# A change to a kernel

A Trainium2 kernel in raw Bass. Each change is traced through the code before it is run; then its result is given, and at the end why.

## The inputs

From the reference program:

~~~python
kernel_name = 'mk_flamingo_gated_d1_seqx_r2_4d47ee'
~~~

The reference program's inputs, by name, type and shape:

~~~text
x: float32 [32, 224, 512]
ctx_1024: float32 [32, 750, 512]
g_xattn: float32 [1]
g_ffn: float32 [1]
L0_xattn_Wq: float32 [512, 512]
L0_xattn_bq: float32 [512]
L0_xattn_Wk: float32 [512, 512]
L0_xattn_bk: float32 [512]
L0_xattn_Wv: float32 [512, 512]
L0_xattn_bv: float32 [512]
L0_xattn_Wo: float32 [512, 512]
L0_xattn_bo: float32 [512]
L0_ffn_Wc: float32 [512, 32, 4]
L0_ffn_bc: float32 [32, 4]
L0_ffn_W1: float32 [32, 4, 512, 32]
L0_ffn_b1: float32 [32, 4, 32]
L0_ffn_W2: float32 [32, 4, 512, 32]
L0_ffn_b2: float32 [32, 4, 512]
~~~

## The kernel

This version passes the check below. Parts that the changes do not touch are left out, as marked.

~~~python
import concourse.bass as bass
from concourse import mybir
from contextlib import ExitStack
import numpy as np
F32 = mybir.dt.float32
F32R = mybir.dt.float32r
F16 = mybir.dt.float16
ALU = mybir.AluOpType
ACT = mybir.ActivationFunctionType
AX = mybir.AxisListType
P = 128
BANK = 512
EPS = 1e-5
UP = 256.0
TIE = 1e-6
def ev(index, per, k=0):
    return per * index + k + 1
class Shapes:
    def __init__(self, x, ctx, wc, w1):
        self.B, self.Q, self.C = x.shape
        self.K = ctx.shape[1]
        self.G, self.S = wc.shape[1:]
        self.ES = self.G * self.S
        self.F = w1.shape[3]
        self.DT = self.C // P
        self.QT = [(0, P), (P, self.Q - P)]
# ... lines 27 to 31 left out
def wait_apart(eng, sem, value, passed):
    eng.wait_ge(sem, value)
    eng.sem_inc(passed, 1)
def attention_and_routing(nc, sh, a, scratch, permT_all):
    B, Q, C, K, DT, KP, KC, QT = sh.B, sh.Q, sh.C, sh.K, sh.DT, sh.KP, sh.KC, sh.QT
    G, NB, ES = sh.G, sh.NB, sh.ES
    SCALE = float(C) ** -0.5
# ... lines 39 to 42 left out
    with ExitStack() as es:
        def sb(name, shape, dt=F32):
            return es.enter_context(nc.sbuf_tensor(name, shape, dt))
        def sem(name):
            return es.enter_context(nc.semaphore(name))
        qkH, qkL = (sb(f"w_qk{h}", [P, DT, C], F32R) for h in "HL")
        woH, woL = (sb(f"w_o{h}", [P, DT, C], F32R) for h in "HL")
        wvoH, wvoL = (sb(f"w_vo{h}", [P, DT, C], F32R) for h in "HL")
        qk_bias = sb("qk_bias", [P, DT])
        key_bias_row = sb("key_bias_row", [P, C])
        key_bias_const = sb("key_bias_const", [P, 1])
        out_bias_row = sb("out_bias_row", [P, C])
        gate = sb("gate", [P, 1])
        wc = sb("wc", [P, DT, ES])
        bc = sb("bc", [P, 1])
        tie = sb("tie", [P, NB, G])
        ident = sb("ident", [P, P])
        minus_half = sb("minus_half", [P, 2])
        mv1, mv2 = (sb(f"mean_var{n}", [P, 2, 2]) for n in (1, 2))
        ctx_raw = [sb(f"ctx_raw{p}", [KP, KC, C]) for p in range(2)]
        x = [sb(f"x{p}", [P, 2, C]) for p in range(2)]
        xn = sb("xn", [P, 2, C])
# ... lines 65 to 70 stand in the diff
        def load_xn(sp, b):
            for q, (q0, n) in enumerate(QT):
# ... lines 73 to 78 stand in the diff
                    return ws.enter_context(nc.sbuf_tensor(name, shape, dt))
# ... lines 80 to 94 stand in the diff
                turned = wsem("wo_turned")
                turned_copied = wsem("wo_turned_copied")
                product = wsem("product_ready")
                split_high, split_low = wsem("weight_high_made"), wsem("weight_low_made")
                high = wsem("high_half_made")
                low = wsem("low_half_made")
                rows = wsem("row_ready")
                rows_out = wsem("row_copied")
                gate_done = wsem("gate_done")
                summed = wsem("bias_summed")
# ... lines 105 to 111 stand in the diff
                                sp.dma_start(cols[:, n, :], a[f"L0_xattn_{name}"].rearrange("(t p) -> p t", p=P)).then_inc(small, 16)
                        sp.dma_start(bo_row[:, :], a["L0_xattn_bo"].rearrange("(o c) -> o c", o=1).broadcast_to([P, C])).then_inc(small, 16)
                        sp.dma_start(g_raw[:, :], a["g_xattn"].rearrange("(o c) -> o c", o=1).broadcast_to([P, 1])).then_inc(small, 16)
                        sp.dma_start(wc[:, :, :], a["L0_ffn_Wc"].rearrange("(t p) e s -> p t (e s)", p=P)).then_inc(small, 16)
                        with nc.allow_non_contiguous_dma(reason="a bias as a column"):
                            sp.dma_start(bc[:, :], a["L0_ffn_bc"].rearrange("e (s o) -> (e s) o", o=1)).then_inc(small, 16)
                        load_xn(sp, 0)
                        load_ctx(sp, 0, 0)
                        load_x(sp, 0, 0)
                        load_ctx(sp, 1, 1)
                        load_x(sp, 1, 1)
                    @block.gpsimd
                    def _(pool):
                        pool.memset(ident[:, :], 0.0).then_inc(iota, 1)
                        pool.memset(minus_half[:, :], -0.5).then_inc(iota, 1)
                        pool.wait_ge(iota, 2)
                        pool.affine_select(out=ident[:, :], in_=ident[:, :], compare_op=ALU.not_equal, fill=1.0,
                                           base=0, pattern=[[-1, P]], channel_multiplier=1).then_inc(iota, 1)
                        for mv in (mv1, mv2):
                            pool.memset(mv[:, :, :], 0.0).then_inc(iota, 1)
# ... lines 132 to 137 stand in the diff
                            (lh, ll), (rh, rl) = lhs, rhs
# ... lines 139 to 145 stand in the diff
                            mm.then_inc(product, 1)
                        for t in range(DT):
                            product_of(4 + t, split["Wq"], split["Wk"], t)
                        pe.wait_ge(iota, 3)
                        pe.wait_ge(loaded["Wo"], 16)
                        for t in range(DT):
                            for o in range(DT):
                                mm = pe.transpose(ps[:, t, o * P:(o + 1) * P], raw["Wo"][:, o, t * P:(t + 1) * P], ident[:, :])
                            mm.then_inc(turned, 1)
                        pe.wait_ge(wide_made, 2)
                        pe.wait_ge(low, DT)
                        for h in range(DT):
                            mm = pe.matmul(ps[:, 5, :], wide[:, 1, h, :], raw["Wq"][:, h, :], start=(h == 0), stop=(h == DT - 1))
                        mm.then_inc(rows, 1)
                        for t in range(DT):
                            for h in range(DT):
                                mm = pe.matmul(ps[:, 6, t:t + 1], raw["Wk"][:, h, t * P:(t + 1) * P], cols[:, 0, h:h + 1],
                                               start=(h == 0), stop=(h == DT - 1))
                        mm.then_inc(rows, 1)
                        for h in range(DT):
                            mm = pe.matmul(ps[:, 7, 0:1], wide[:, 1, h, :], cols[:, 0, h:h + 1], start=(h == 0), stop=(h == DT - 1))
                        mm.then_inc(rows, 1)
                        pe.wait_ge(turned_copied, DT)
                        for h in range(DT):
                            mm = pe.matmul(ps[:, 4, :], wide[:, 0, h, :], woT[:, h, :], start=(h == 0), stop=(h == DT - 1))
                        mm.then_inc(rows, 1)
                        pe.wait_ge(split_low, 3 * DT)
                        pe.wait_ge(low, 2 * DT)
                        for t in range(DT):
# ... lines 175 to 191 stand in the diff
                        for t in range(DT):
                            act.wait_ge(turned, t + 1)
                            act.activation(woH[:, t, :], ps[:, t, :], ACT.Copy).then_inc(high, 1)
# ... lines 195 to 211 stand in the diff
                        product_lows(qkH, qkL, 0, 4)
                        for t in range(DT):
                            dve.wait_ge(high, DT + t + 1)
                            dve.tensor_copy(woT[:, t, :], ps[:, t, :]).then_inc(turned_copied, 1)
                            dve.wait_ge(turned_copied, t + 1)
                            dve.tensor_tensor(woL[:, t, :], woT[:, t, :], woH[:, t, :].bitcast(F32), ALU.subtract).then_inc(low, 1)
                        dve.wait_ge(rows, 4)
                        dve.tensor_tensor(out_bias_row[:, :], ps[:, 4, :], bo_row[:, :], ALU.add).then_inc(summed, 1)
                        dve.wait_ge(summed, 1)
                        dve.wait_ge(gate_done, 1)
                        dve.tensor_scalar(out_bias_row[:, :], out_bias_row[:, :], gate[:, :], None, ALU.mult).then_inc(rows_out, 1)
# ... lines 223 to 228 stand in the diff
        ctxTH, ctxTL = (sb(f"ctxT{h}", [P, DT, K], F32R) for h in "HL")
        xnTH, xnTL = (sb(f"xnT{h}", [P, DT, Q], F32R) for h in "HL")
        atH, atL = (sb(f"at{h}", [P, DT, Q], F32R) for h in "HL")
        probs = sb("probs", [P, 2, K])
        pTH, pTL = (sb(f"probsT{h}", [KP, KC, Q], F32R) for h in "HL")
        oTH, oTL = (sb(f"oT{h}", [P, DT, Q], F32R) for h in "HL")
        xn2 = sb("xn2", [P, 2, C])
        dot_junk = sb("dot_junk", [P, C], F16)
# ... lines 237 to 245 stand in the diff
        total = sb("prob_sum", [P, 2])
        share = sb("gate_over_sum", [P, 2, 2])
        best = sb("best_logit", [P, NB])
        ps = es.enter_context(nc.psum_tensor("ps", [P, 8 * BANK], F32))
        x_out = [sem(f"x_out{p}") for p in range(2)]
        halves_out = sem("halves_out")
        ctxT_ready, ctxT_high, ctxT_low = sem("ctxT_ready"), sem("ctxT_high"), sem("ctxT_low")
        xnT_ready, xnT_high, xnT_low = sem("xnT_ready"), sem("xnT_high"), sem("xnT_low")
        at_ready, at_high, at_low = sem("at_ready"), sem("at_high"), sem("at_low")
        scores_ready, probs_ready = sem("scores_ready"), sem("probs_ready")
        pT_ready, pT_high, pT_low = sem("pT_ready"), sem("pT_high"), sem("pT_low")
        oT_ready, oT_high, oT_low = sem("oT_ready"), sem("oT_high"), sem("oT_low")
        direct_ready, direct_added = sem("direct_ready"), sem("direct_added")
        attended_ready, attended_added = sem("attended_ready"), sem("attended_added")
# ... lines 260 to 270 stand in the diff
        best_found, perm_ready = sem("best_found"), sem("perm_ready")
        def by_part(v):
            return v.rearrange("n (p t) -> n t p", t=DT)
        def bank(n, rows=P, cols=BANK):
            return ps[0:rows, n * BANK:n * BANK + cols]
        FILLS = ([("xnT", n, 1) for n in range(2)] + [("xn2T", n, -1) for n in range(2)] + [("pT", n, 0) for n in range(3)]
                 + [("ctxT", 0, 1), ("logits", 0, -1)] + [("ctxT", n, 1) for n in range(1, 8)])
        FREED = {"xn2T": (xn2T_copied, 2), "ctxT": (ctxT_low, 8), "logits": (logits_read, 1), "pT": (pT_low, 3), "xnT": (xnT_low, 2)}
        def ring(kind, n):
            at = next(f for f, (k, m, _) in enumerate(FILLS) if (k, m) == (kind, n))
            return at, 4 + at % 4
        def exists(step, batch_off):
            if not isinstance(step, int):
                return True
            return 0 <= step + batch_off < B
        def wait_ring(pe, step, kind, n):
            at, _ = ring(kind, n)
            back = 0
            while True:
                at -= 4
                if at < 0:
                    at, back = at + len(FILLS), back + 1
                k, m, off = FILLS[at]
                if isinstance(step, int) and step - back < -1:
                    return
                if not isinstance(step, int) or exists(step - back, off):
                    freed, per = FREED[k]
# ... lines 298 to 304 stand in the diff
                one(1, 1)
            pairs = max((B - 4) // 2, 0)
            if pairs:
                with eng.Fori(1, 1 + pairs) as m:
                    one(2 * m, 0)
                    one(2 * m + 1, 1)
            for s in range(2 + 2 * pairs, B - 1):
                one(s, s % 2)
            one(B - 1, (B - 1) % 2)
            one(B, B % 2)
        def flags(s):
            if not isinstance(s, int):
                return True, True, True, True
            return s >= 1, 0 <= s < B, 0 <= s + 1 < B, s + 2 < B
        def ctx_arrived(b, par):
            return 8 * (b - par) + 16
        def x_arrived(b, par):
            return 16 * (b - par) + 32
        def score_view(q):
            n = QT[q][1]
# ... lines 325 to 327 left out
        with nc.Block() as block:
            @block.sync
            def _(sp):
                def one(s, par):
                    tail, now, nxt, after = flags(s)
                    if tail:
                        t = s - 1
                        o = 1 - par
                        for q, (q0, n) in enumerate(QT):
                            sp.wait_ge(attended_added, ev(t, 2, q))
                            sp.dma_start(scratch["x2"][t, q0:q0 + n, :], x[o][0:n, q, :]).then_inc(x_out[o], 16)
                    if now and after:
                        sp.wait_ge(ctxT_ready, ev(s, 8, 7))
                        sp.wait_ge(ctx_low, ev(s, KC, KC - 1))
                        load_ctx(sp, s + 2, par)
                    if tail and nxt:
                        sp.wait_ge(x_out[o], 16 * (t - o) + 32)
                        sp.wait_ge(xn2_ready, ev(t, 2, 1))
                        load_x(sp, s + 1, o)
                    if tail:
                        for q, (q0, n) in enumerate(QT):
                            sp.wait_ge(half_low, ev(t, 2, q))
                            sp.dma_start(scratch["halves"][t, q0:q0 + n], halves[0:n, q, :, :, :]).then_inc(halves_out, 16)
                    if nxt and after:
                        sp.wait_ge(xnT_ready, ev(s + 1, 2, 1))
                        sp.wait_ge(keydot, ev(s + 1, 2, 1))
                        load_xn(sp, s + 2)
                    if isinstance(s, int) and s == B:
                        for o in range(2):
                            sp.wait_ge(x_out[o], 32 * (B // 2 if B % 2 == 0 else (B + 1 - o) // 2))
                        sp.wait_ge(halves_out, 32 * B)
                steps(sp, one)
            @block.gpsimd
# ... lines 361 to 380 stand in the diff
                            pool.tensor_tensor(ctxL[:, c, :], ctx_raw[1 - par][:, c, :], ctxH[:, c, :].bitcast(F32),
                                               ALU.subtract).then_inc(ctx_low, 1)
                steps(pool, one)
            @block.scalar
            def _(act):
                def one(s, par):
                    tail, now, nxt, _ = flags(s)
                    t, f = s - 1, s + 1
                    def exps(q):
                        n = QT[q][1]
                        act.wait_ge(shift_ready, ev(s, 2, q))
                        if not isinstance(s, int) or s >= 1:
                            act.wait_ge(pT_ready, ev(s - 1, 3, 2))
                        act.activation(probs[0:n, q, :].rearrange("p (a b) -> p a b", b=KH), score_view(q),
                                       ACT.Exp, bias=shift[0:n, q, 1:2], scale=SCALE,
                                       accum_out=total[0:n, q:q + 1]).then_inc(probs_ready, 1)
                    def high_pair(dst, kind, b, per, n, ready, done, rows=P):
                        act.wait_ge(ready, ev(b, per, n))
                        _, bk = ring(kind, n)
                        act.activation(dst[:, 2 * n:2 * n + 2, :], bank(bk, rows, 2 * Q).rearrange("p (a q) -> p a q", a=2),
                                       ACT.Copy).then_inc(done, 1)
# ... lines 402 to 406 left out
                    def ctxT_highs(ns):
                        for n in ns:
                            act.wait_ge(ctxT_ready, ev(f, 8, n))
                            _, bk = ring("ctxT", n)
                            act.activation(ctxTH[:, n // 2, n % 2 * KH:n % 2 * KH + KH], bank(bk, P, KH), ACT.Copy).then_inc(ctxT_high, 1)
                    def oT_highs(h):
                        act.wait_ge(oT_ready, ev(s, 2, h))
                        act.activation(oTH[:, 2 * h:2 * h + 2, :], bank(2 + h, P, 2 * Q).rearrange("p (a q) -> p a q", a=2),
                                       ACT.Copy).then_inc(oT_high, 1)
# ... lines 416 to 422 left out
                    if tail:
                        if not isinstance(s, int) or t >= 1:
                            act.wait_ge(halves_out, 32 * t)
                        for q, (_, n) in enumerate(QT):
                            act.wait_ge(xn2_ready, ev(t, 2, q))
                            act.activation(halves[0:n, q, :, 0, :], by_part(xn2[0:n, q, :]), ACT.Copy, scale=UP).then_inc(half_high, 1)
# ... lines 429 to 454 left out
                    if nxt:
                        act.wait_ge(ctx_in[1 - par], ctx_arrived(f, 1 - par))
                        for c in range(KC):
                            act.activation(ctxH[:, c, :], ctx_raw[1 - par][:, c, :], ACT.Copy).then_inc(ctx_high, 1)
                steps(act, one)
            @block.vector
            def _(dve):
                def one(s, par):
# ... lines 463 to 465 left out
                    if tail:
                        for q, (_, n) in enumerate(QT):
# ... lines 468 to 470 left out
                            dve.scalar_tensor_tensor(xt[0:n, q, :], bank(2 + q, n), share[0:n, q, 1:2], xt[0:n, q, :],
                                                     ALU.mult, ALU.add).then_inc(attended_added, 1)
                            dve.wait_ge(attended_added, ev(t, 2, q))
                            dve.bn_stats(st2[0:n, q, :], xt[0:n, q, :]).then_inc(stats2, 1)
                        for q, (_, n) in enumerate(QT):
                            wait_apart(dve, stats2, ev(t, 2, q), passed_dve)
                            dve.bn_aggr(mv2[0:n, q, :], st2[0:n, q, :]).then_inc(meanvar2, 1)
                    def maxes(q):
                        n = QT[q][1]
# ... lines 480 to 483 left out
                        dve.tensor_scalar(shift[0:n, q, 0:1], top[0:n, q:q + 1], kb[0:n, q, 1:2], -SCALE, ALU.add, ALU.mult).then_inc(shift_part, 1)
                        dve.wait_ge(shift_part, ev(s, 2, q))
                        dve.scalar_tensor_tensor(shift[0:n, q, 1:2], kb[0:n, q, 1:2], SCALE, shift[0:n, q, 0:1],
                                                 ALU.mult, ALU.add).then_inc(shift_ready, 1)
                    def low_pair(lo, hi, kind, b, per, n, high, done, rows=P):
# ... lines 489 to 491 left out
                        dve.tensor_tensor(lo[:, at, :], bank(bk, rows, 2 * Q).rearrange("p (a q) -> p a q", a=2),
                                          hi[:, at, :].bitcast(F32), ALU.subtract).then_inc(done, 1)
                    def at_lows(h):
                        dve.wait_ge(at_high, ev(f, 4, 2 * h + 1))
                        for m in (2 * h, 2 * h + 1):
                            ins = dve.scalar_tensor_tensor(atL[:, m, :], bank(h)[:, m % 2 * Q:m % 2 * Q + Q], qk_bias[:, m:m + 1],
                                                           atH[:, m, :].bitcast(F32), ALU.add, ALU.subtract)
                        ins.then_inc(at_low, 1)
                    def ctxT_lows(ns):
                        for n in ns:
# ... lines 502 to 504 left out
                            dve.tensor_tensor(ctxTL[:, n // 2, at], bank(bk, P, KH), ctxTH[:, n // 2, at].bitcast(F32),
                                              ALU.subtract).then_inc(ctxT_low, 1)
                    def oT_lows(h):
                        dve.wait_ge(oT_high, ev(s, 2, h))
                        at = slice(2 * h, 2 * h + 2)
                        dve.tensor_tensor(oTL[:, at, :], bank(2 + h, P, 2 * Q).rearrange("p (a q) -> p a q", a=2),
                                          oTH[:, at, :].bitcast(F32), ALU.subtract).then_inc(oT_low, 1)
                    def add_direct(q):
                        n = QT[q][1]
                        dve.wait_ge(direct_ready, ev(f, 2, q))
                        dve.wait_ge(bias_added, ev(f, 2, q))
                        dve.scalar_tensor_tensor(xf[0:n, q, :], bank(q, n), gate[0:n, :], xf[0:n, q, :],
                                                 ALU.mult, ALU.add).then_inc(direct_added, 1)
                    if now:
                        maxes(0)
                    if tail:
                        dve.wait_ge(rstd2, ev(t, 1))
# ... lines 522 to 524 left out
                        for q, (_, n) in enumerate(QT):
                            dve.tensor_scalar(xn2[0:n, q, :], xt[0:n, q, :], mv2[0:n, q, 0:1], rs2[0:n, q:q + 1],
                                              ALU.subtract, ALU.mult).then_inc(xn2_ready, 1)
# ... lines 528 to 530 left out
                    if tail:
                        for q, (_, n) in enumerate(QT):
                            dve.wait_ge(half_high, ev(t, 2, q))
                            dve.wait_ge(xn2_ready, ev(t, 2, q))
                            dve.scalar_tensor_tensor(halves[0:n, q, :, 1, :], by_part(xn2[0:n, q, :]), UP, halves[0:n, q, :, 0, :],
                                                     ALU.mult, ALU.subtract).then_inc(half_low, 1)
                    if now:
                        maxes(1)
                    if nxt:
                        at_lows(0)
                        for q, (_, n) in enumerate(QT):
                            dve.wait_ge(xn_ready, ev(f, 2, q))
                            if q:
                                dve.wait_ge(keydot, ev(f, 2, q - 1))
                            dve.tensor_tensor_reduce(out=dot_junk[0:n, :], in0=xn[0:n, q, :], in1=key_bias_row[0:n, :],
                                                     scale=1.0, scalar=0.0, op0=ALU.mult, op1=ALU.add,
                                                     accum_out=kb[0:n, q, 0:1]).then_inc(keydot, 1)
                        at_lows(1)
                        for q, (_, n) in enumerate(QT):
                            dve.wait_ge(keydot, ev(f, 2, q))
                            dve.tensor_scalar(kb[0:n, q, 1:2], kb[0:n, q, 0:1], key_bias_const[0:n, :], None, ALU.add).then_inc(keybias, 1)
# ... lines 552 to 557 left out
                    if tail:
                        dve.wait_ge(logits_ready, ev(t, 1))
                        _, bk = ring("logits", 0)
                        dve.scalar_tensor_tensor(logits[:, 0, :, :], bank(bk, P, Q).rearrange("p (n t) -> p n t", t=G), bc[:, 0:1],
                                                 tie[:, :, :], ALU.add, ALU.add).then_inc(logits_read, 1)
                        dve.wait_ge(logits_read, ev(t, 1))
                        dve.tensor_reduce(best[:, :], logits[:, 0, :, :], AX.X, ALU.max).then_inc(best_found, 1)
                        dve.wait_ge(best_found, ev(t, 1))
                        dve.tensor_tensor(permT_all[:, bass.ds(t * Q, Q)].rearrange("p (n t) -> p n t", t=G), logits[:, 0, :, :],
                                          best[:, :].unsqueeze(2).broadcast_to([P, NB, G]), ALU.is_equal).then_inc(perm_ready, 1)
                    if nxt:
                        ctxT_lows(range(1, 4))
                    if now:
                        for q, (_, n) in enumerate(QT):
                            dve.wait_ge(probs_ready, ev(s, 2, q))
                            dve.reciprocal(share[0:n, q, 0:1], total[0:n, q:q + 1]).then_inc(recip, 1)
                        for q, (_, n) in enumerate(QT):
                            dve.wait_ge(recip, ev(s, 2, q))
                            dve.tensor_scalar(share[0:n, q, 1:2], share[0:n, q, 0:1], gate[0:n, :], None, ALU.mult).then_inc(share_ready, 1)
                        oT_lows(0)
# ... lines 578 to 596 stand in the diff
            @block.tensor
            def _(pe):
                def three(out, lhs, rhs, first, last):
                    (lh, ll), (rh, rl) = lhs, rhs
                    pe.matmul(out, lh, rl, start=first, stop=False)
                    pe.matmul(out, ll, rh, start=False, stop=False)
                    return pe.matmul(out, lh, rh, start=False, stop=last)
                def ctx_turn(f, s, par, ns):
                    for n in ns:
                        wait_ring(pe, s, "ctxT", n)
                        _, bk = ring("ctxT", n)
                        for j in range(3):
                            c = n % 2 * 3 + j
                            mm = pe.transpose(bank(bk)[:, j * KP:(j + 1) * KP], ctx_raw[1 - par][:, c, n // 2 * P:(n // 2 + 1) * P],
                                              ident[0:KP, 0:KP])
                        mm.then_inc(ctxT_ready, 1)
                def turn_tokens(src, kind, s, done):
                    for h in range(2):
                        wait_ring(pe, s, kind, h)
                        _, bk = ring(kind, h)
                        for d in (2 * h, 2 * h + 1):
                            for q, (q0, n) in enumerate(QT):
# ... lines 619 to 621 left out
                def one(s, par):
                    tail, now, nxt, _ = flags(s)
                    t, f = s - 1, s + 1
                    def scores(q):
                        q0, n = QT[q]
# ... lines 627 to 644 left out
                    def out_tile(bk, q, lhs, rhs, done):
                        q0, n = QT[q]
# ... lines 647 to 654 left out
                    if nxt:
                        pe.wait_ge(xn_ready, ev(f, 2, 1))
                        turn_tokens(xn, "xnT", s, xnT_ready)
# ... lines 658 to 671 left out
                    if now:
                        pe.wait_ge(probs_ready, ev(s, 2, 1))
                        for n in range(3):
                            wait_ring(pe, s, "pT", n)
                            _, bk = ring("pT", n)
                            for j, c in enumerate((2 * n, 2 * n + 1)):
                                for q, (q0, rows) in enumerate(QT):
# ... lines 679 to 719 left out
def experts_up(nc, sh, a, scratch, permT_all):
    ES, F, N, DT, C = sh.ES, sh.F, sh.N, sh.DT, sh.C
# ... lines 722 to 732 left out
    with ExitStack() as es:
        def sb(name, shape, dt=F32):
            return es.enter_context(nc.sbuf_tensor(name, shape, dt))
        def sem(name):
            return es.enter_context(nc.semaphore(name))
# ... lines 738 to 769 left out
        with nc.Block() as block:
# ... lines 771 to 788 left out
                def one(k, par):
                    if not first(k, 1):
                        sp.wait_ge(up_done, ev(k - 2, DT, DT - 1))
                    if not first(k):
                        load_w1(k, par)
                        store(k - 1, 1 - par)
# ... lines 795 to 803 left out
            def _(pool):
# ... lines 805 to 810 left out
                def one(k, par):
                    for f in range(FILLS):
                        if first(k):
                            pool.wait_ge(perm_copied, min((f + 1) * FT, TT))
                        if not first(k, 1):
                            pool.wait_ge(gathered, ev(k - 2, PER, (DT - 1) * FILLS + f))
                        ts = slice(f * FT, (f + 1) * FT)
                        pool.tensor_tensor(pick[par][:, ts, :, :], perm[:, ts, bass.ds(k * EB, EB)].unsqueeze(3).broadcast_to([P, FT, EB, GP]),
                                           pieces[:, :].unsqueeze(1).unsqueeze(1).broadcast_to([P, FT, EB, GP]), ALU.mult).then_inc(pick_made, 1)
                blocks(pool, one)
            def evacuate(eng, which, k, parts):
                for t in parts:
                    for f in range(FILLS):
# ... lines 824 to 831 left out
                        if which == 0:
                            eng.activation(dst, src, ACT.Copy, scale=1.0 / UP).then_inc(moved[0], 1)
                        else:
                            eng.tensor_scalar(dst, src, 1.0 / UP, None, ALU.mult).then_inc(moved[1], 1)
            @block.scalar
            def _(act):
                def one(k, par):
                    evacuate(act, 0, k, range(1))
                    if not first(k):
                        relu(k - 1, 1 - par)
                    evacuate(act, 0, k, range(1, DT))
# ... lines 843 to 860 left out
                def one(k, par):
                    evacuate(dve, 1, k, range(DT))
# ... lines 863 to 907 left out
                def one(k, par):
                    for t in range(DT):
                        gather(k, par, t)
                        if t > 0:
                            up(k, par, t - 1)
                        elif not first(k):
                            up(k - 1, 1 - par, DT - 1)
                blocks(pe, one)
                up(BLKS - 1, 1, DT - 1)
def experts_down(nc, sh, a, scratch, out):
    ES, F, N, DT, C, G = sh.ES, sh.F, sh.N, sh.DT, sh.C, sh.G
# ... lines 919 to 923 left out
    QW = C // 4
    HW = C // 2
# ... lines 926 to 934 left out
    with ExitStack() as es:
        def sb(name, shape, dt=F32):
            return es.enter_context(nc.sbuf_tensor(name, shape, dt))
        def sem(name):
            return es.enter_context(nc.semaphore(name))
        w2T = sb("w2T", [P, NJ, C])
# ... lines 941 to 947 left out
        b2H, b2L = (sb(f"b2{h}", [P, C], F32R) for h in "HL")
# ... lines 949 to 979 left out
        with nc.Block() as block:
# ... lines 981 to 1018 left out
                def one(k):
                    here, before = parts(k)
                    if before:
                        pairs(k - 1, 1)
                    if here and not (known(k) and k + 1 >= NBLK):
                        sp.wait_ge(wide_made, ev(k, FQ, FQ - 1))
                        load_hidden(k + 1)
                        sp.wait_ge(perm_cast, ev(k, 1))
                        load_choices(k + 1)
                    if here:
                        pairs(k, 0)
# ... lines 1030 to 1033 left out
            def _(pool):
                make_masks(nc, pool, pieces, masks)
                pool.wait_ge(masks, 3)
                def one(k):
                    if not parts(k)[0]:
                        return
                    pool.wait_ge(hid_in, 16 * ev(k, 1))
                    for g in range(FQ):
                        if not (known(k) and k == 0):
                            pool.wait_ge(down, ev(k - 1, 4 * FQ, 3 * FQ + g))
                        at = slice(g * JG, (g + 1) * JG)
                        pool.tensor_tensor(wide[:, at, :, :], hid[:, at, :].unsqueeze(2).broadcast_to([P, JG, 4, GB]),
                                           pieces[:, :].unsqueeze(1).unsqueeze(3).broadcast_to([P, JG, 4, GB]), ALU.mult).then_inc(wide_made, 1)
                blocks(pool, one)
            @block.scalar
            def _(act):
# ... lines 1050 to 1052 left out
                act.activation(b2H[:, :], b2, ACT.Copy).then_inc(b2_high, 1)
                def one(k):
                    here, _ = parts(k)
                    if not here:
                        return
                    for q in range(4):
                        for g in range(FQ):
                            act.wait_ge(down, ev(k, 4 * FQ, q * FQ + g))
                            if g == 0 and not (known(k) and k == 0 and q < 2):
                                act.wait_ge(turned, ev(k, 4, q - 2) if q >= 2 else ev(k - 1, 4, q + 2))
                            act.activation(stage[:, q % 2, g * JG:(g + 1) * JG, :], ps[:, g % RING, :].rearrange("p (j d) -> p j d", j=JG),
                                           ACT.Copy).then_inc(staged, 1)
                        if q == 1:
                            act.wait_ge(choices_in, 16 * ev(k, 1))
                            if not (known(k) and k == 0):
                                act.wait_ge(summed, ev(pair(k - 1, 1, PAIRS - 1), 1))
                            act.activation(permR[:, :], choices[:, :], ACT.Copy).then_inc(perm_cast, 1)
                blocks(act, one)
            @block.vector
            def _(dve):
# ... lines 1073 to 1080 left out
                dve.tensor_tensor(b2L[:, :], b2, b2H[:, :].bitcast(F32), ALU.subtract).then_inc(b2_low, 1)
# ... lines 1082 to 1093 left out
                def add(k, h):
                    for i in range(PAIRS):
# ... lines 1096 to 1098 left out
                        dve.scalar_tensor_tensor(xt, sum_bank(i), gate[:, 0:1], xt, ALU.mult, ALU.add).then_inc(added, 1)
                def one(k):
                    here, before = parts(k)
                    if here:
                        turn(k, 0)
                    if before:
                        add(k - 1, 1)
                    if here:
                        turn(k, 1)
                        if known(k) and k == 0:
                            turn_w2(3)
                        turn(k, 2)
                        add(k, 0)
                        turn(k, 3)
# ... lines 1113 to 1151 left out
                def one(k):
                    here, before = parts(k)
                    if here:
                        downs(k, 0)
                    if before:
                        sums(k - 1, 1)
                    if here:
                        downs(k, 1)
                        downs(k, 2)
                        sums(k, 0)
                        downs(k, 3)
                blocks(pe, one)
def flamingo_gated(nc, a, out):
    sh = Shapes(a["x"], a["ctx_1024"], a["L0_ffn_Wc"], a["L0_ffn_W1"])
    scratch = {
        "x2": nc.dram_tensor("x2_scratch", [sh.B, sh.Q, sh.C], F32, kind="Internal").ap(),
# ... lines 1168 to 1192 left out
~~~

## The check

Each version is built for the chip and then run in the instruction-level simulator with its race detector on. The run must end, and the outputs must be finite and agree with the reference within bounds. A version can fail by a data race, a semaphore race, a deadlock, NaN or inf, wrong values, a read of memory that it has not written, or a refusal by the build. The simulator fills memory that was never written with NaN and refuses most reads of bytes that still belong to an earlier tile.

## Change 1, to the kernel above

~~~diff
--- before.py
+++ after.py
@@ -65,6 +65,10 @@
         ctx_in = [sem(f"ctx_in{p}") for p in range(2)]
         x_in = [sem(f"x_in{p}") for p in range(2)]
         xn_in = sem("xn_in")
+        st1 = sb("bn_stats1", [P, 2, 6])
+        ve1, rs1 = sb("var_eps1", [P, 2]), sb("rstd1", [P, 2])
+        stats1, meanvar1, vareps1, rstd1, xn_ready = (sem(n) for n in ("stats1", "meanvar1", "vareps1", "rstd1", "xn_ready"))
+        passed_dve, passed_pool = sem("passed_by_dve"), sem("passed_by_pool")
         def load_x(sp, b, par):
             for q, (q0, n) in enumerate(QT):
                 sp.dma_start(x[par][0:n, q, :], x_d[b, q0:q0 + n, :]).then_inc(x_in[par], 16)
@@ -73,6 +77,23 @@
                 sp.dma_start(xn[0:n, q, :], x_d[b, q0:q0 + n, :]).then_inc(xn_in, 16)
         def load_ctx(sp, b, par):
             sp.dma_start(ctx_raw[par][:, :, :], ctx_v[b]).then_inc(ctx_in[par], 16)
+        def x_stats(dve, b):
+            dve.wait_ge(xn_in, 32 * b + 32)
+            for q, (_, n) in enumerate(QT):
+                dve.bn_stats(st1[0:n, q, :], xn[0:n, q, :]).then_inc(stats1, 1)
+            for q, (_, n) in enumerate(QT):
+                wait_apart(dve, stats1, ev(b, 2, q), passed_dve)
+                dve.bn_aggr(mv1[0:n, q, :], st1[0:n, q, :]).then_inc(meanvar1, 1)
+        def x_normalise(dve, b):
+            dve.wait_ge(rstd1, ev(b, 1))
+            for q, (_, n) in enumerate(QT):
+                dve.tensor_scalar(xn[0:n, q, :], xn[0:n, q, :], mv1[0:n, q, 0:1], rs1[0:n, q:q + 1],
+                                  ALU.subtract, ALU.mult).then_inc(xn_ready, 1)
+        def rstd(pool, b, meanvar, mv, ve, vareps, rs, rs_sem):
+            wait_apart(pool, meanvar, ev(b, 2, 1), passed_pool)
+            pool.tensor_scalar(ve[:, :], mv[:, :, 1], EPS, 1.0, ALU.add, ALU.mult).then_inc(vareps, 1)
+            wait_apart(pool, vareps, ev(b, 1), passed_pool)
+            pool.tensor_tensor(rs[:, :], ve[:, :], minus_half[:, 0:2], ALU.pow).then_inc(rs_sem, 1)
         def weights():
             with ExitStack() as ws:
                 def wb(name, shape, dt=F32):
@@ -80,15 +101,15 @@
                 def wsem(name):
                     return ws.enter_context(nc.semaphore(name))
                 raw = {n: wb(f"raw_{n}", [P, DT, C]) for n in ("Wq", "Wk", "Wv", "Wo")}
-                SPLIT = ("Wq", "Wk", "Wv")
-                split = {n: [wb(f"{n}_{h}", [P, DT, C], F32R) for h in "HL"] for n in SPLIT}
+                split = {n: [wb(f"{n}_{h}", [P, DT, C], F32R) for h in "HL"] for n in ("Wq", "Wk", "Wv")}
                 cols = wb("bias_cols", [P, 3, DT])
                 wide = wb("bias_wide", [P, 2, DT, P])
                 woT = wb("woT", [P, DT, C])
                 bo_row = wb("bo_row", [P, C])
                 g_raw = wb("g_raw", [P, 1])
                 ps = ws.enter_context(nc.psum_tensor("ps_weights", [P, 8, BANK], F32))
-                loaded = {n: wsem(f"{n}_loaded") for n in raw}
+                qk_loaded = [wsem(f"Wq_Wk_loaded{h}") for h in range(DT)]
+                loaded = {n: wsem(f"{n}_loaded") for n in ("Wo", "Wv")}
                 small = wsem("small_loaded")
                 iota = wsem("constants_made")
                 wide_made = wsem("wide_made")
@@ -105,7 +126,10 @@
                 with nc.Block() as block:
                     @block.sync
                     def _(sp):
-                        for n in ("Wq", "Wk", "Wo", "Wv"):
+                        for h in range(DT):
+                            for n in ("Wq", "Wk"):
+                                sp.dma_start(raw[n][:, h, :], a[f"L0_xattn_{n}"][h * P:(h + 1) * P, :]).then_inc(qk_loaded[h], 16)
+                        for n in ("Wo", "Wv"):
                             sp.dma_start(raw[n][:, :, :], a[f"L0_xattn_{n}"].rearrange("(t p) c -> p t c", p=P)).then_inc(loaded[n], 16)
                         for n, name in enumerate(("bq", "bk", "bv")):
                             with nc.allow_non_contiguous_dma(reason="a bias as columns"):
@@ -132,6 +156,7 @@
                         ties = np.linspace(0.0, TIE, G, dtype=np.float32)
                         for t in range(G):
                             pool.memset(tie[:, :, t], float(ties[t])).then_inc(iota, 1)
+                        rstd(pool, 0, meanvar1, mv1, ve1, vareps1, rs1, rstd1)
                     @block.tensor
                     def _(pe):
                         def product_of(bank, lhs, rhs, t):
@@ -139,7 +164,7 @@
                             at = slice(t * P, (t + 1) * P)
                             for h in range(DT):
                                 if lhs is split["Wq"] and t == 0:
-                                    pe.wait_ge(split_low, DT + h + 1)
+                                    pe.wait_ge(split_low, 2 * (h + 1))
                                 pe.matmul(ps[:, bank, :], lh[:, h, at], rl[:, h, :], start=(h == 0), stop=False)
                                 pe.matmul(ps[:, bank, :], ll[:, h, at], rh[:, h, :], start=False, stop=False)
                                 mm = pe.matmul(ps[:, bank, :], lh[:, h, at], rh[:, h, :], start=False, stop=(h == DT - 1))
@@ -175,17 +200,17 @@
                             product_of(t, split["Wv"], (woH, woL), t)
                     @block.scalar
                     def _(act):
-                        def highs(name):
-                            act.wait_ge(loaded[name], 16)
-                            for t in range(DT):
-                                act.activation(split[name][0][:, t, :], raw[name][:, t, :], ACT.Copy).then_inc(split_high, 1)
                         def product_highs(dst, first, bank):
                             for t in range(DT):
                                 act.wait_ge(product, first + t + 1)
                                 act.activation(dst[:, t, :], ps[:, bank + t, :], ACT.Copy).then_inc(high, 1)
-                        highs("Wq")
-                        highs("Wk")
-                        highs("Wv")
+                        for h in range(DT):
+                            act.wait_ge(qk_loaded[h], 32)
+                            for name in ("Wq", "Wk"):
+                                act.activation(split[name][0][:, h, :], raw[name][:, h, :], ACT.Copy).then_inc(split_high, 1)
+                        act.wait_ge(loaded["Wv"], 16)
+                        for h in range(DT):
+                            act.activation(split["Wv"][0][:, h, :], raw["Wv"][:, h, :], ACT.Copy).then_inc(split_high, 1)
                         act.wait_ge(small, 16 * 7)
                         act.activation(gate[:, :], g_raw[:, :], ACT.Tanh).then_inc(gate_done, 1)
                         product_highs(qkH, 0, 4)
@@ -195,17 +220,15 @@
                         product_highs(wvoH, DT, 0)
                     @block.vector
                     def _(dve):
-                        def lows(number):
-                            hi, lo = split[SPLIT[number]]
-                            for t in range(DT):
-                                dve.wait_ge(split_high, number * DT + t + 1)
-                                dve.tensor_tensor(lo[:, t, :], raw[SPLIT[number]][:, t, :], hi[:, t, :].bitcast(F32), ALU.subtract).then_inc(split_low, 1)
                         def product_lows(hi, lo, first, bank):
                             for t in range(DT):
                                 dve.wait_ge(high, first + t + 1)
                                 dve.tensor_tensor(lo[:, t, :], ps[:, bank + t, :], hi[:, t, :].bitcast(F32), ALU.subtract).then_inc(low, 1)
-                        for number in range(3):
-                            lows(number)
+                        in_order = [(name, h) for h in range(DT) for name in ("Wq", "Wk")] + [("Wv", h) for h in range(DT)]
+                        for number, (name, h) in enumerate(in_order):
+                            hi, lo = split[name]
+                            dve.wait_ge(split_high, number + 1)
+                            dve.tensor_tensor(lo[:, h, :], raw[name][:, h, :], hi[:, h, :].bitcast(F32), ALU.subtract).then_inc(split_low, 1)
                         dve.wait_ge(small, 16 * 7)
                         for n, col in enumerate((2, 1)):
                             dve.tensor_copy(wide[:, n, :, :], cols[:, col, :].unsqueeze(2).broadcast_to([P, DT, P])).then_inc(wide_made, 1)
@@ -223,6 +246,9 @@
                         dve.tensor_copy(key_bias_row[:, :], ps[:, 5, :]).then_inc(rows_out, 1)
                         dve.tensor_copy(qk_bias[:, :], ps[:, 6, 0:DT]).then_inc(rows_out, 1)
                         dve.tensor_copy(key_bias_const[:, :], ps[:, 7, 0:1]).then_inc(rows_out, 1)
+                        dve.wait_ge(iota, 5)
+                        x_stats(dve, 0)
+                        x_normalise(dve, 0)
                         product_lows(wvoH, wvoL, 2 * DT, 0)
         weights()
         ctxH, ctxL = (sb(f"ctx{h}", [KP, KC, C], F32R) for h in "HL")
@@ -237,9 +263,8 @@
         halves = sb("token_halves", [P, 2, DT, 2, P], F16)
         xn2T = sb("xn2T", [P, DT, Q])
         logits = sb("logits", [P, 2, NB, G])
-        st1, st2 = (sb(f"bn_stats{n}", [P, 2, 6]) for n in (1, 2))
-        ve1, ve2 = (sb(f"var_eps{n}", [P, 2]) for n in (1, 2))
-        rs1, rs2 = (sb(f"rstd{n}", [P, 2]) for n in (1, 2))
+        st2 = sb("bn_stats2", [P, 2, 6])
+        ve2, rs2 = sb("var_eps2", [P, 2]), sb("rstd2", [P, 2])
         kb = sb("query_key_bias", [P, 2, 2])
         top = sb("row_max", [P, 2])
         shift = sb("exp_shift", [P, 2, 2])
@@ -260,11 +285,9 @@
         xn2T_ready, xn2T_copied = sem("xn2T_ready"), sem("xn2T_copied")
         logits_ready, logits_read = sem("logits_ready"), sem("logits_read")
         ctx_high, ctx_low = sem("ctx_high"), sem("ctx_low")
-        stats1, meanvar1, vareps1, rstd1, xn_ready = (sem(n) for n in ("stats1", "meanvar1", "vareps1", "rstd1", "xn_ready"))
         stats2, meanvar2, vareps2, rstd2, xn2_ready = (sem(n) for n in ("stats2", "meanvar2", "vareps2", "rstd2", "xn2_ready"))
         keydot, keybias = sem("keydot"), sem("keybias")
         bias_added = sem("bias_added")
-        passed_dve, passed_pool = sem("passed_by_dve"), sem("passed_by_pool")
         rowmax, shift_part, shift_ready = sem("rowmax"), sem("shift_part"), sem("shift_ready")
         recip, share_ready = sem("recip"), sem("share_ready")
         half_high, half_low = sem("half_high"), sem("half_low")
@@ -298,7 +321,6 @@
                     pe.wait_ge(freed, ev(step - back + off, per, m))
                     return
         def steps(eng, one):
-            one(-2, 0)
             one(-1, 1)
             one(0, 0)
             if B > 2:
@@ -361,20 +383,15 @@
             def _(pool):
                 def one(s, par):
                     tail, now, nxt, after = flags(s)
-                    def rstd(b, meanvar, mv, ve, vareps, rs, rs_sem):
-                        wait_apart(pool, meanvar, ev(b, 2, 1), passed_pool)
-                        pool.tensor_scalar(ve[:, :], mv[:, :, 1], EPS, 1.0, ALU.add, ALU.mult).then_inc(vareps, 1)
-                        wait_apart(pool, vareps, ev(b, 1), passed_pool)
-                        pool.tensor_tensor(rs[:, :], ve[:, :], minus_half[:, 0:2], ALU.pow).then_inc(rs_sem, 1)
                     if tail:
-                        rstd(s - 1, meanvar2, mv2, ve2, vareps2, rs2, rstd2)
+                        rstd(pool, s - 1, meanvar2, mv2, ve2, vareps2, rs2, rstd2)
                     if nxt:
                         pool.wait_ge(x_in[1 - par], x_arrived(s + 1, 1 - par))
                         for q, (_, n) in enumerate(QT):
                             xv = x[1 - par][0:n, q, :]
                             pool.tensor_tensor(xv, xv, out_bias_row[0:n, :], ALU.add).then_inc(bias_added, 1)
                     if after:
-                        rstd(s + 2, meanvar1, mv1, ve1, vareps1, rs1, rstd1)
+                        rstd(pool, s + 2, meanvar1, mv1, ve1, vareps1, rs1, rstd1)
                     if nxt:
                         for c in range(KC):
                             pool.wait_ge(ctx_high, ev(s + 1, KC, c))
@@ -578,19 +595,11 @@
                     if nxt:
                         ctxT_lows(range(4, 8))
                     if after:
-                        dve.wait_ge(xn_in, 32 * g + 32)
-                        for q, (_, n) in enumerate(QT):
-                            dve.bn_stats(st1[0:n, q, :], xn[0:n, q, :]).then_inc(stats1, 1)
-                        for q, (_, n) in enumerate(QT):
-                            wait_apart(dve, stats1, ev(g, 2, q), passed_dve)
-                            dve.bn_aggr(mv1[0:n, q, :], st1[0:n, q, :]).then_inc(meanvar1, 1)
+                        x_stats(dve, g)
                     if now:
                         oT_lows(1)
                     if after:
-                        dve.wait_ge(rstd1, ev(g, 1))
-                        for q, (_, n) in enumerate(QT):
-                            dve.tensor_scalar(xn[0:n, q, :], xn[0:n, q, :], mv1[0:n, q, 0:1], rs1[0:n, q:q + 1],
-                                              ALU.subtract, ALU.mult).then_inc(xn_ready, 1)
+                        x_normalise(dve, g)
                     if nxt:
                         add_direct(1)
                 steps(dve, one)
~~~

### Trace

1. The hunks in order.
   - Hunk 1 (line 65): st1, ve1, rs1 and semaphores stats1, meanvar1, vareps1, rstd1, xn_ready, passed_dve, passed_pool move up.
   - Hunk 2: helpers `x_stats`, `x_normalise`, `rstd` become shared functions.
   - Hunk 3: `loaded` for Wq and Wk becomes `qk_loaded[h]`, four semaphores.
   - Hunk 4: Wq and Wk are loaded in 128-row pieces.
   - Hunk 5: pool runs `rstd(pool, 0, ...)` at the end of the weights block.
   - Hunk 6: PE waits `split_low` at `2 * (h + 1)`.
   - Hunk 7: ACT makes high halves interleaved; hunk 8: DVE low halves likewise.
   - Hunk 9: DVE adds `wait_ge(iota, 5)`, `x_stats(dve, 0)`, `x_normalise(dve, 0)`.
   - Hunks 10 and 11: old declarations go. Hunk 12: `one(-2, 0)` goes. Hunks 13 and 14: calls to the helpers replace inline code.

2. Load pieces. `a["L0_xattn_Wq"][h*P:(h+1)*P, :]` into `raw[n][:, h, :]`. The old view "(t p) c -> p t c" puts row t*128+p at [p, t], so the same bytes land. DT = C/128; bank 4+t for t in range(DT) and `ps[:, 4:8]` gives DT = 4, C = 512. Two DMAs raise `qk_loaded[h]` by 16 each, and ACT waits 32, the full total of both. Partial counts cannot satisfy 32 early, since only 32 exist.

3. Other waits on the removed `loaded["Wq"]` or `loaded["Wk"]`. PE uses `raw["Wo"]` under `loaded["Wo"]`, which remains. PE reads `raw["Wq"]` and `raw["Wk"]` in the bias rows after `pe.wait_ge(low, DT)`; that follows product highs, products and split_low of all eight pieces, hence ACT's waits. DVE reads `raw[name][:, h, :]` after `split_high >= number+1`, which ACT raised after its wait. The printed hunk gaps at lines 27 to 31 and 39 to 42 cannot hold waits on these, since the semaphores did not exist there. Every use of `SPLIT` and `lows` is replaced, in hunks 3 and 8. All closed.

4. Split order. ACT order: (Wq,0),(Wk,0),(Wq,1),(Wk,1),...,(Wk,3),(Wv,0..3), 12 increments. DVE `in_order` is identical, so number 0 waits 1 for Wq0, number 7 waits 8 for Wk3, number 11 waits 12 for Wv3. PE in the first product waits 2 at h=0: Wq0 and Wk0 lows exist; at h=3 waits 8: all Wq and Wk pieces. It reads `rl[:, h, :]`, `ll[:, h, at]` and the highs, all of index h. For t = 1..3 the wait is already covered. The later `split_low, 3*DT` = 12 matches. In-order increments on each strict FIFO engine make these counts meaningful.

5. Does ACT's order create a deadlock? ACT waits qk pieces, then Wv, then small 16*7, then products. SP issues all these DMAs without waits. `small` count is unchanged: three bias columns, bo, g, wc, bc = 7. No cycle.

6. The pool block. iota increments: ident memset 1, minus_half 2, affine_select 3, mv1 memset 4, mv2 memset 5, then G tie memsets. Each from the one engine. DVE `wait_ge(iota, 5)` covers the mv1 zeroing before `bn_aggr` writes mv1. Could tie memsets supply 5 while an mv memset is unfinished? Increments from one engine follow its FIFO in ordering of completion; the Trainium skill warns of cores running ahead, but an instruction completes only when all eight cores are done, and mv1 is the fourth. DVE's bn_aggr for q=1 writes only n = Q-128 partitions, the rest stay the memset 0, so `mv[:, :, 1]` over 128 partitions is defined.

7. pool `rstd`: `wait_apart(pool, meanvar1, ev(0,2,1)=2)`, raised by both bn_aggr. The pool reads mv1, including bytes memset by pool itself on the same partitions; is that ordered? meanvar1 >= 2 follows DVE's `iota >= 5`, so the memset is complete before it. `minus_half` was waited as iota >= 2 earlier by pool. ve is written [P,2]; `vareps1 >= 1` orders the second op. rs1 gets all 128 partitions. `rstd1` becomes 1, DVE waits `ev(0,1)` = 1. Pool is last in its stream here, so nothing behind it is blocked. SBUF only, legal for Pool.

8. DVE's `x_stats(dve, 0)`: waits `xn_in >= 32`; SP issues `load_xn(sp, 0)` in this block, two DMAs of 16. `bn_stats` q=0 raises stats1 to 1, q=1 to 2. Then waits 1 and 2 before bn_aggr. `x_normalise`: xn_ready gets 2, xn is normalised in place. mv1 read by DVE is after rstd1, which follows meanvar1 = 2. Is bn_stats read of xn ordered before the write in place? Through stats1 and meanvar1, yes.

9. Placement in DVE's stream: before `product_lows(wvoH, wvoL, 2*DT, 0)`. ACT's `product_highs(wvoH, DT, 0)` does not depend on it; PE's product Wv waits `low, 2*DT` raised earlier. Pool waits DVE and DVE waits pool, but pool's rstd needs only bn_aggr. No cycle. Does PE wait on `rows_out`? Its lines 175 region shows only `product_of` after 2*DT. Unaffected.

10. Removed `one(-2, 0)`. flags(-2): tail false, now false, nxt = 0 <= -1 false, after = 0 < B true. So only `after` lines ran. SP: `now and after` no, `nxt and after` no, so nothing. Pool: rstd(0), now in the block. ACT: prints nothing under bare after. DVE: x_stats and normalise for g = s+2 = 0, now in the block. PE has `tail, now, nxt, _`, so nothing. The left-out lines inside DVE's 463 to 465 define g. Work for batch 0 is done exactly once.

11. Counts afterwards: one(-1): after = 1 < B, `load_xn(sp, 1)` waits xnT_ready for batch 0 and keydot; x_stats(1) waits xn_in >= 64. stats1 waits 3, 4; meanvar1 4; vareps1 2; rstd1 2; xn_ready 4. All continue from batch 0, as the semaphores live in the outer `es` and are not in `weights()`. In a middle trip s = 2, b = 4: xn_in 160, stats1 9 and 10. Same as earlier. Last use s = B-3, b = B-1.

12. WAR on rs1/mv1 across batches: x_stats(1) in one(-1) writes st1 after batch 0's bn_aggr, which DVE's wait on rstd1 covers through meanvar1, and pool read mv1 before rstd1 which DVE waited. bn_aggr(1) writes mv1 after the reads of x_normalise(0); the block end separates them. Pool's rs1 write for batch 1 is after meanvar1 >= 4, after the DVE's normalise of batch 0. ve1 was read by the pow before rstd1.

13. Does the passed semaphore matter? `wait_apart` raises `passed_dve` by 1 with no waiter printed; it merely splits. Both sems are only moved, so one allocation each. Is a sequencer `sem_inc` from DVE and the two blocks a semaphore race? Nobody waits on it.

14. Lifetime of memory. st1, ve1, rs1 are allocated before weights(), so the peak in weights grows by 48+8+8 bytes per partition, each perhaps padded: negligible against a sum that cannot be formed without the left-out tail. Formable sum, C=512, DT=4: qk, wo, wvo six times 8 KiB = 48; raw 32; split 48; woT 8; wide 4; ctx_raw two at KC*2 KiB (KC=6) = 24; x 8, xn 4; rows 6, wc, tie and ident small. About 185 KiB, below 208.

15. Semaphore number in weights: net plus two for loaded, plus seven moved. Enough, since the main phase holds more.

16. Weighing. The riskiest new access is pool's rs1/mv1 exchange with DVE inside the weights block, closed by `dve.wait_ge(iota, 5)` together with `wait_apart(pool, meanvar, ev(b, 2, 1), passed_pool)` and `dve.wait_ge(rstd1, ev(b, 1))`. Interleaved split counts also agree across ACT, DVE and PE. No fault was found, so the forecast is a pass.

Verdict before the run: it passes the check (chance of passing: 88 in 100).

### Result

The version passed the check.

## Why change 1 passed

A near version failed with a data race:

~~~text
RaceCondition: Single-core race (core 0)
WRITE(mean_var1) without proper synchronization with prior op WRITE(mean_var1) which is Pool instruction #9, but this WRITE is only synchronized with Pool instructions through #8.
Prior Instruction I-85 :  PL Memset out=[dt.float32@mean_var1_set:[[4, 128], [1, 4]]] mode=Const constant=0  update:S[constants_made]++1
Current Instruction I-389 : DVE BNStatsAggregate out=[dt.float32@mean_var1_set:[[4, 128], [1, 2]]] in=[dt.float32@bn_stats1_set:[[12, 128], [1, 6]]]  update:S[meanvar1]++1
~~~

From that version to this one:

~~~diff
--- before.py
+++ after.py
@@ -247,4 +247,5 @@
                         dve.tensor_copy(qk_bias[:, :], ps[:, 6, 0:DT]).then_inc(rows_out, 1)
                         dve.tensor_copy(key_bias_const[:, :], ps[:, 7, 0:1]).then_inc(rows_out, 1)
+                        dve.wait_ge(iota, 5)
                         x_stats(dve, 0)
                         x_normalise(dve, 0)
~~~

The tightest place is `mv1`, which Pool zeroes and DVE then fills inside the same block. Pool raises `iota` for `ident`, `minus_half`, `affine_select`, `mv1` and `mv2`, so the `mv1` memset is the fourth increment and `dve.wait_ge(iota, 5)` covers it.

Before the change, the first `bn_aggr` ran in the later block, and the end of the `weights()` block separated it from the memset. Moving `x_stats(dve, 0)` forward removes that separation.

The near version differs only by lacking the wait. Its message names the pair: the Pool memset I-85 of `mean_var1`, and the DVE `BNStatsAggregate` I-389, ordered only through Pool #8 while the memset is #9. The order through #8 likely comes by way of PE's `pe.wait_ge(iota, 3)`, whose results DVE waits for; that count stops at `affine_select`, one increment short.

The deciding rule, in the message and in the Trainium skill's architecture page, is that engines run independently and meet only through semaphores. A late memset could erase the mean and variance on a chip (not run).

Afterwards `meanvar1` at 2 and `rstd1` at 1 order the exchange with Pool, and the interleaved `split_high` and `split_low` counts agree.

The trace in hindsight. The forecast was right. Step 6 decided it: it counted the `mv1` memset as increment 4 and named `dve.wait_ge(iota, 5)` as its cover, which is the line the near version lacks.

No conclusion in the trace is false here. Step 2 does quote `ps[:, 4:8]`, which no printed line contains; its `DT` of 4 stands all the same, since `product_of(4 + t, ...)` must stay within 8 banks and `n // 2` of the eight `ctxT` fills reaches 3.

The counts hold on recount: 12 split increments, 7 small loads, `xn_in` 64 for batch 1 and 160 for batch 4, `stats1` 9 and 10. Step 10 rested partly on left-out lines, for the definition of `g` and the unprinted ACT and PE bodies. Step 14's space total was partial, and the pass settles that the kernel fits. The pass also settles the doubts over deadlock and batch 0 being prepared once, in the simulator.

To carry over. When work moves from a later block into the one that initialises its buffers, count the initialiser's semaphore up to the buffer's own memset and check that the consumer waits at least that far; order obtained through a third engine may stop short.
